# A change to a kernel

A Trainium2 kernel in raw Bass. Each change is traced through the code before it is run; then its result is given, and at the end why.

## The inputs

From the reference program:

~~~python
kernel_name = 'mk_conv_attn_hybrid_d2_conv_nchw256_r2_97eb2b'
~~~

The reference program's inputs, by name, type and shape:

~~~text
x: float32 [16, 128, 32, 32]
L0_conv_gamma: float32 [128]
L0_conv_beta: float32 [128]
L0_conv_run_mean: float32 [128]
L0_conv_run_var: float32 [128]
L0_conv_qkv_w: float32 [384, 128]
L0_conv_qkv_b: float32 [384]
L0_conv_out_w: float32 [128, 128]
L0_conv_out_b: float32 [128]
L1_attn_kln_weight: float32 [8, 1, 16]
L1_attn_kln_bias: float32 [8, 1, 16]
L1_attn_vln_weight: float32 [8, 1, 16]
L1_attn_vln_bias: float32 [8, 1, 16]
L1_ffn_gate_w: float32 [128, 8]
L1_ffn_gate_b: float32 [8]
L1_ffn_W1: float32 [8, 128, 256]
L1_ffn_b1: float32 [8, 256]
L1_ffn_W2: float32 [8, 256, 128]
L1_ffn_b2: float32 [8, 128]
~~~

## The kernel

This version passes the check below. Parts that the changes do not touch are left out, as marked.

~~~python
from contextlib import ExitStack
import concourse.bass as bass
from concourse import mybir
P = 128
EPS_BN = 1e-5
EPS_LN = 1e-5
EPS_HEAD = 1e-5
ALU = mybir.AluOpType
ACT = mybir.ActivationFunctionType
AX = mybir.AxisListType
F32 = mybir.dt.float32
BF16 = mybir.dt.bfloat16
I32 = mybir.dt.int32
U32 = mybir.dt.uint32
class Linear:
    def __init__(self, pair, multiples, scratch, scale=1, plus=0):
        self.pair, self.multiples, self.scratch, self.scale, self.plus = pair, multiples, scratch, scale, plus
# ... lines 18 to 26 left out
    def count(self, eng):
        if self.plus == 0:
            return self.multiples[self.scale]
        eng.reg_add(self.scratch, self.multiples[self.scale], self.plus)
        return self.scratch
def number(n):
    return n.value() if isinstance(n, Linear) else n
def conv_attention_hybrid_kernel(
# ... lines 35 to 44 left out
    L1_attn_kln_weight: bass.AP,
    L1_attn_kln_bias: bass.AP,
    L1_attn_vln_weight: bass.AP,
    L1_attn_vln_bias: bass.AP,
    L1_ffn_gate_w: bass.AP,
    L1_ffn_gate_b: bass.AP,
    L1_ffn_W1: bass.AP,
    L1_ffn_b1: bass.AP,
    L1_ffn_W2: bass.AP,
    L1_ffn_b2: bass.AP,
    out: bass.AP,
):
    B, C, IMH, IMW = x.shape
    N = IMH * IMW
    BLK = N // P
    NH = 4
    HD = C // NH
# ... lines 62 to 64 left out
    NG = C // G16
    E, _, HID = L1_ffn_W1.shape
    HC = HID // P
    TOKENS = B * N
    TILE = 2 * P
    CAP = TOKENS + TILE
    UNROLL = 8
    DEPTH = 4
    TILES = -(-(2 * TOKENS // TILE + E - 1) // UNROLL) * UNROLL
    ROUNDS = TILES // UNROLL
    SPARE = TILES - 2 * TOKENS // TILE
    MOST = TOKENS // TILE
    WAT, DAT, ROW = C, C + E, C + 2 * E
# ... lines 78 to 88 stand in the diff
    SHARED.update({
        "q0": (1, 1), "k0": (2, 1), "q1": (4, 1), "k1": (5, 1), "v0": (6, 1), "v1": (7, 1),
        "proj0": (8, -1), "proj1": (11, -1), "zT0": (19, -1), "zT1": (20, -1),
        "gram": (29, -1), "usum": (30, -1),
# ... lines 93 to 97 left out
    def in_range(lag, pair, p):
        return not isinstance(pair, int) or 0 <= 2 * pair + p + lag < B
    def image(lag, pair, p):
        return 2 * (pair + (p + lag) // 2) + (p + lag) % 2, pair + (p + lag) // 2, (p + lag) % 2
    def turn(name, pair, p):
        bank = BANK[name]
        mine = [n for n in ORDER if BANK[n] == bank]
        if isinstance(pair, int):
            it = 2 * pair + p
            done = sum(in_range(SHARED[n][1], 0, k) for k in range(FIRST, it) for n in mine)
            return done + sum(in_range(SHARED[n][1], 0, it) for n in mine[:mine.index(name)])
        before = sum(in_range(SHARED[n][1], 0, k) for k in range(FIRST, LOOP_FROM) for n in mine)
        return 2 * len(mine) * pair + (before + len(mine) * (p - LOOP_FROM) + mine.index(name))
    def at_quarter(q, pair, p):
        return [n for n in ORDER if SHARED[n][0] == q and in_range(SHARED[n][1], pair, p)]
    def iterations(eng, body):
        for it in range(FIRST, LOOP_FROM):
            body(it // 2, it % 2)
        multiples = {m: eng.alloc_register(f"pair_times_{m}") for m in SCALES}
        scratch = eng.alloc_register("wait_value")
        with eng.Fori(LOOP_FROM // 2, LOOP_FROM // 2 + LOOP_PAIRS) as register:
# ... lines 119 to 123 left out
        for it in range(LOOP_FROM + 2 * LOOP_PAIRS, LAST + 1):
            body(it // 2, it % 2)
    def positive(value):
        return not isinstance(value, int) or value > 0
    def count(eng, value):
        return value.count(eng) if isinstance(value, Linear) else value
# ... lines 130 to 141 left out
    with ctx:
        def sb(name, shape, dt=F32):
            return ctx.enter_context(nc.sbuf_tensor(name, shape, dt))
        def sem(name):
            return ctx.enter_context(nc.semaphore(name))
        POOL_HEADS = 2
        t2_dram = nc.dram_tensor("t2_scratch", [B, P, BLK, C], F32, kind="Internal").ap()
        sorted_dram = nc.dram_tensor("sorted_scratch", [E * CAP + SPARE * TILE, ROW], F32, kind="Internal").ap()
        y_dram = nc.dram_tensor("y_scratch", [2 * TOKENS, C], F32, kind="Internal").ap()
        ident = sb("ident", [P, P])
# ... lines 152 to 177 left out
        pad_row = sb("pad_row", [P, ROW])
# ... lines 179 to 190 left out
        v_sb = sb("v_sb", [P, 2, BLK, C])
# ... lines 192 to 199 left out
        t1 = sb("t1", [P, BLK, C])
        stats = sb("stats", [P, 2, BLK, 6])
        mv = sb("mv", [P, 2, BLK, 2])
        rstd = sb("rstd", [P, 2, 3, BLK])
# ... lines 204 to 210 stand in the diff
        usum = sb("usum_sb", [P, 1])
        udiag = sb("udiag", [P, P])
        kvw = sb("kvw", [P, 5, P])
        kcc = sb("kcc", [P, 1])
# ... lines 215 to 229 stand in the diff
        ring = probs[:, :, :].rearrange("p s n -> p (s n)")
        w1 = ring[:, 0:E * HID].rearrange("p (e i) -> p e i", e=E)
        w2 = ring[:, E * HID:2 * E * HID].rearrange("p (e j c) -> p e j c", e=E, j=HC)
        b2 = ring[:, 2 * E * HID:2 * E * HID + E * C].rearrange("p (e c) -> p e c", e=E)
        tables = ring[:, 2 * E * HID + E * C:]
        hid = [ring[:, (14 + i) * 512:(15 + i) * 512].rearrange("p (j n) -> p j n", j=HC) for i in (0, 1)]
        z_rows = [pairs[:, i, 0:2 * ROW].rearrange("p (k c) -> p k c", k=2)
# ... lines 237 to 242 left out
        b2_tile = [rest[:, i // 2, TILE + i % 2 * C:TILE + (i % 2 + 1) * C] for i in range(4)]
        b1_tile = sb("b1_tile", [P, 2, HC])
        w_tile = sb("w_tile", [P, UNROLL, 2])
        d_tile = sb("d_tile", [P, UNROLL, 2], U32)
        t2_all = stacks[:, :, :, :, :].rearrange("p i a h n -> p (i a h n)").bitcast(F32)\
            .rearrange("p (b k c) -> p b k c", b=B, k=BLK)
        y_in = [[ring[:, (2 * i + c) * 512:(2 * i + c + 1) * 512].rearrange("p (k c) -> p k c", c=C)
                 for c in (0, 1)] for i in range(4)]
        outT = [ring[:, (8 + i) * 512:(9 + i) * 512] for i in range(4)]
        bank = [ctx.enter_context(nc.psum_tensor(f"bank{i}", [P, 512], F32)) for i in range(8)]
# ... lines 253 to 269 left out
        stacked1 = [[sem(f"stacked1_{i}_{h}") for h in range(NH)] for i in (0, 1)]
# ... lines 271 to 293 left out
        z2_ready = sem("z2_ready")
# ... lines 295 to 298 left out
        ss_ready = sem("ss_ready")
# ... lines 300 to 312 left out
        cw_ready = sem("cw_ready")
        t2_stored = sem("t2_stored")
        prefix_step = sem("prefix_step")
        slot_step = sem("slot_step")
# ... lines 317 to 323 stand in the diff
        t2_loaded = sem("t2_loaded")
        z_loaded = [sem(f"z_loaded{i}") for i in range(DEPTH)]
        zT_ps = sem("zT_ps")
        zT_tile_ready = sem("zT_tile_ready")
# ... lines 328 to 350 left out
        def _(sp):
# ... lines 352 to 379 left out
            def iteration(pair, p):
                if in_range(1, pair, p):
                    b, pr, par = image(1, pair, p)
# ... lines 383 to 395 left out
                    for h in range(NH):
                        src = slice(HD * h, HD * h + HD)
                        for r in range(2):
                            rows = slice(2 * HD * r, 2 * HD * r + 2 * HD)
                            sp.dma_start(qs1[rows, par, h, :],
                                         part[src, r, 0, :].unsqueeze(1).broadcast_to([HD, 2, N]))\
                              .then_inc(stacked1[par][h], 16)
                            sp.dma_start(ks1[rows, par, h, :], part[src, 0:2, 1, :])\
                              .then_inc(stacked1[par][h], 16)
                    sp.wait_ge(low_ready, count(sp, 4 * b + 4))
                    apart(sp, 4 * b + 4)
                    for h in range(NH):
                        src = slice(HD * h, HD * h + HD)
                        sp.dma_start(qs2[0:2 * HD, par, h, :], part[src, 0:3:2, 0, :])\
                          .then_inc(stacked2[par], 16)
                        for g, k in enumerate((2, 0)):
                            sp.dma_start(ks2[g:2 * HD:2, par, h, :], part[src, k, 1, :])\
                              .then_inc(stacked2[par], 16)
                if in_range(0, pair, p):
                    b, _, _ = image(0, pair, p)
                    if positive(2 * b):
# ... lines 417 to 419 left out
                if in_range(-2, pair, p):
                    b, _, _ = image(-2, pair, p)
                    sp.wait_ge(t2_ready, count(sp, 2 * b + 2))
                    apart(sp, 2 * b + 2)
                    sp.dma_start(t2_dram[number(b)], t2[:, :, :]).then_inc(t2_stored, 16)
            iterations(sp, iteration)
            sp.wait_ge(probs_used, 8 * B)
            sp.wait_ge(table_step, TABLE_STEPS)
            for e in range(E):
                end = sp.value_load(region_end[0:1, e:e + 1], min_val=0, max_val=E * CAP)
                for i in range(TILE // P):
                    sp.dma_start(sorted_dram[bass.ds(end + i * P, P), :], pad_row[:, :]).then_inc(pads_in, 16)
            sp.dma_start(w1, L1_ffn_W1.rearrange("e c h -> c e h")).then_inc(experts_in, 16)
            sp.dma_start(w2, L1_ffn_W2.rearrange("e (j p) c -> p e j c", p=P)).then_inc(experts_in, 16)
# ... lines 434 to 440 stand in the diff
                if positive(t - DEPTH + 1):
                    sp.wait_ge(zT_ps, t - DEPTH + 1)
                    sp.wait_ge(d_tile_ready, t - DEPTH + 1)
                first = sp.value_load(tile_row[0:1, bass.ds(t, 1)], min_val=0, max_val=E * CAP + (SPARE - 1) * TILE)
                sp.dma_start(z_rows[i % DEPTH],
                             sorted_dram[bass.ds(first, TILE), :].rearrange("(k p) c -> p k c", p=P))\
# ... lines 447 to 449 left out
            sp.wait_ge(exp_done, 64 * B)
            sp.wait_ge(t2_stored, 16 * B)
            with sp.Fori(1, B // 2 + 1) as r:
                for i in range(UNROLL):
                    load_rows(r, i)
                sp.dma_start(t2_all[:, bass.ds(2 * r - 2, 2), :, :],
                             t2_dram[bass.ds(2 * r - 2, 2)].rearrange("b p k c -> p b k c"))\
                  .then_inc(t2_loaded, 16)
            with sp.Fori(B // 2 + 1, ROUNDS) as r:
# ... lines 459 to 462 left out
            STEPS2 = B // 2
            def load_y(r, i):
                half = i % 2
                if positive(4 * r):
                    sp.wait_ge(outT_ps, 4 * r + i - 3)
                for c in (0, 1):
                    first = (2 * r + i // 2) * N + (c * TOKENS + half * HALF)
                    sp.dma_start(y_in[i][c], y_dram[bass.ds(first, HALF), :].rearrange("(k p) c -> p k c", p=P))\
# ... lines 471 to 487 left out
        def _(pool):
            g = nc.gpsimd
            g.memset(ident[:, :], 0.0).then_inc(pool_const, 1)
# ... lines 491 to 503 left out
            for e in range(E):
                g.memset(rank_w[:, e:e + 1], float(E - e)).then_inc(pool_const, 1)
            g.memset(u[:, :, C:C + 1], 1.0).then_inc(pool_const, 1)
            g.memset(tri[:, :], 1.0).then_inc(pool_const, 1)
            g.memset(emask[:, :, :], 1.0).then_inc(pool_const, 1)
            g.memset(pad_row[:, 0:DAT], 0.0).then_inc(pool_const, 1)
            g.memset(pad_row[:, DAT:ROW], float(4 * TOKENS)).then_inc(pool_const, 1)
# ... lines 511 to 515 left out
            for e in range(E):
                g.memset(region[:, e:e + 1], float(e * CAP)).then_inc(pool_const, 1)
# ... lines 518 to 524 left out
            g.tensor_scalar(bn_tmp[:, 0:1], bn[:, 3:4], EPS_BN, 1.0, ALU.add, ALU.mult).then_inc(bn_step, 1)
            pool.wait_ge(bn_step, 1)
            g.tensor_tensor(bn_tmp[:, 1:2], bn_tmp[:, 0:1], power[:, 0, 0:1], ALU.pow).then_inc(bn_step, 1)
            def split_ml(b, c):
                half, which = c // 2, c % 2
# ... lines 530 to 534 left out
                g.tensor_tensor(rest[:, c % 2, :], raw[:, c % 2, :], part[:, 0, which, cols], ALU.subtract)\
# ... lines 536 to 538 left out
                g.tensor_scalar(part[:, 1, which, cols], rest[:, c % 2, :], 1.0, 0.0, ALU.mult, ALU.add)\
# ... lines 540 to 542 left out
                g.tensor_tensor(part[:, 2, which, cols], rest[:, c % 2, :], part[:, 1, which, cols],
                                ALU.subtract).then_inc(low_ready, 1)
            def deviations(b, which):
                step = rstd_step[which]
                pool.wait_ge(mv_ready[which], count(pool, b + 1))
                apart(pool, b + 1)
                r = rstd[:, which, :, :]
                g.tensor_scalar(r[:, 0, :], mv[:, which, :, 1], EPS_LN, 1.0, ALU.add, ALU.mult)\
# ... lines 551 to 555 left out
                apart(pool, 4 * b + 2)
                g.tensor_tensor(r[:, 2, :], mv[:, which, :, 0], r[:, 1, :], ALU.mult).then_inc(step, 1)
                pool.wait_ge(step, count(pool, 4 * b + 3))
                apart(pool, 4 * b + 3)
# ... lines 560 to 575 stand in the diff
                apart(pool, 8 * b + 4 * half + 4)
                g.tensor_tensor(a, a, rden[:, :], ALU.mult).then_inc(norm_step, 1)
# ... lines 578 to 583 stand in the diff
                if positive(8 * b + s):
                    pool.wait_ge(probs_used, count(pool, 8 * b + s))
                    apart(pool, b)
                first = 8 * (s % 2)
                g.tensor_tensor(pairs[:, 0:POOL_HEADS, :], probs[:, first:first + POOL_HEADS, :],
                                probs[:, first + 4:first + 4 + POOL_HEADS, :], ALU.add).then_inc(pairs_pool, 1)
            def iteration(pair, p):
                for q in range(QUARTERS):
                    s, j = divmod(q, 4)
                    lag, before_s = step_before(s)
                    if j == 1 and in_range(lag, pair, p):
                        add_pairs(image(lag, pair, p)[0], before_s)
                    if in_range(1, pair, p):
                        b, _, _ = image(1, pair, p)
                        if q == 2:
                            _, prp, parp = image(0, pair, p)
                            if positive(prp + 1):
# ... lines 601 to 604 left out
                                apart(pool, prp)
                        if q in (2, 3, 4, 6):
                            split_ml(b, (2, 3, 4, 6).index(q))
                    if in_range(-2, pair, p):
# ... lines 609 to 617 stand in the diff
                            norm(b, 1)
                        if q == 13:
                            deviations(b, 0)
                        if q == 18:
# ... lines 622 to 625 left out
                        if q == 22:
                            pool.wait_ge(ss_ready, count(pool, b + 1))
                            apart(pool, b + 1)
                            g.tensor_scalar(ss16[:, 1, :], ss16[:, 0, :], 1.0 / (G16 - 1), 0.0, ALU.mult, ALU.add)\
# ... lines 630 to 634 left out
                        if q == 26:
                            pool.wait_ge(rs_step, count(pool, 2 * b + 2))
                            apart(pool, 2 * b + 2)
                            g.tensor_tensor(grouped(u[:, :, 0:C]), grouped(d16[:, :, :]), wide16(rs16[:, 1, :]),
                                            ALU.mult).then_inc(u_ready, 1)
                    if q == 26 and in_range(0, pair, p):
                        norm(image(0, pair, p)[0], 0)
# ... lines 642 to 657 left out
        def _(act):
# ... lines 659 to 664 left out
            def piece(name, pair, p):
                b, _, par = image(SHARED[name][1], pair, p)
                if name[:4] == "mrow":
                    s = int(name[4:])
                    half, h = (1, s) if s < 4 else (0, s - 4)
                    ps = from_shared(name, pair, p)
                    a.activation(qs2[64:66, par, h, half * HALF:(half + 1) * HALF], ps[64:66, :], ACT.Copy)\
                     .then_inc(mrow_ready, 1)
                elif name in ("q0", "k0", "q1", "k1"):
                    which, half = "qk".index(name[0]), int(name[1])
                    ps = from_shared(name, pair, p)
                    if name == "q0":
                        _, prp, parp = image(0, pair, p)
                        if positive(prp + 1):
# ... lines 679 to 682 left out
                    a.activation(part[:, 0, which, half * HALF:(half + 1) * HALF], ps[:, :], ACT.Identity,
                                 bias=bqk[:, which:which + 1]).then_inc(high_ready, 1)
                    c = 2 * half + which
                    if positive(4 * b + c - 1):
                        act.wait_ge(rest_ready, count(act, 4 * b + c - 1))
                    a.activation(raw[:, c % 2, :], ps[:, :], ACT.Identity,
                                 bias=bqk[:, which:which + 1]).then_inc(raw_ready, 1)
                elif name in ("v0", "v1"):
                    half = int(name[1])
                    ps = from_shared(name, pair, p)
                    a.activation(v_sb[:, par, 4 * half:4 * half + 4, :].rearrange("p k c -> p (k c)"), ps[:, :],
                                 ACT.Copy).then_inc(v_ready, 1)
                elif name[:4] == "proj":
                    half = int(name[4])
                    ps = from_shared(name, pair, p)
                    if positive(2 * b):
                        act.wait_ge(t2_ready, count(act, 2 * b))
                    a.activation(t1[:, 4 * half:4 * half + 4, :].rearrange("p k c -> p (k c)"), ps[:, :],
                                 ACT.Copy).then_inc(t1_ready, 1)
                elif name[:2] == "zT":
                    half = int(name[2])
                    ps = from_shared(name, pair, p)
                    a.activation(zT[:, half * HALF:(half + 1) * HALF], ps[:, :], ACT.Copy)\
                     .then_inc(zT_ready, 1)
# ... lines 707 to 712 stand in the diff
                     .then_inc(z2T_ready, 1)
            def normalise(b, which, src, dst, done):
                act.wait_ge(rstd_step[which], count(act, 4 * b + 4))
                for k in range(BLK):
                    a.activation(dst[:, k, :], src[:, k, :], ACT.Identity, bias=rstd[:, which, 0, k:k + 1],
                                 scale=rstd[:, which, 1, k:k + 1]).then_inc(done, 1)
            def out_of_psum(b, half):
                act.wait_ge(probs_used, count(act, 8 * b + 4 * half + 4))
                if half == 0 and positive(2 * b):
                    act.wait_ge(t1_ready, count(act, 2 * b))
                a.activation(avn[:, half * HALF:(half + 1) * HALF], av_ps[:, :], ACT.Copy).then_inc(av_out, 1)
                if positive(2 * b + half):
                    act.wait_ge(norm_step, count(act, 2 * b + half))
                a.activation(rden[:, :], den_ps[:, :], ACT.Copy).then_inc(av_out, 1)
            def iteration(pair, p):
                for q in range(QUARTERS):
                    s, j = divmod(q, 4)
                    if q == 4 and in_range(-1, pair, p):
                        out_of_psum(image(-1, pair, p)[0], 1)
                    if q == 20 and in_range(0, pair, p):
                        out_of_psum(image(0, pair, p)[0], 0)
                    if in_range(0, pair, p):
                        b, _, par = image(0, pair, p)
                        for t in (2 * j, 2 * j + 1):
                            tile = 64 * b + 8 * s + t
                            if t == 0:
                                if positive(8 * b + s - 1):
                                    act.wait_ge(probs_used, count(act, 8 * b + s - 1))
                            act.wait_ge(st_ready, count(act, tile + 1))
                            a.activation(probs[:, 8 * (s % 2) + t, :], st_ps[t % 2][:, :], ACT.Exp,
                                         scale=float(C) ** -0.5).then_inc(exp_done, 1)
                    for name in at_quarter(q, pair, p):
                        piece(name, pair, p)
                    if q == 0 and in_range(-1, pair, p):
                        b, _, _ = image(-1, pair, p)
# ... lines 748 to 757 stand in the diff
                        b, _, _ = image(-1, pair, p)
                        act.wait_ge(d_ready, count(act, b + 1))
                        a.activation(sq16[:, :, :], d16[:, :, :], ACT.Square).then_inc(sq_ready, 1)
                    if q == 13 and in_range(-2, pair, p):
                        b, _, _ = image(-2, pair, p)
                        act.wait_ge(lsub_ready, count(act, b + 1))
                        a.activation(lg[:, 1, :, :], lg[:, 0, :, :], ACT.Exp).then_inc(gexp_ready, 1)
            iterations(act, iteration)
            def hidden(r, i):
# ... lines 767 to 769 left out
                if positive(t - 1):
# ... lines 771 to 774 left out
            def weighted(r, i):
# ... lines 776 to 778 left out
                if positive(r):
# ... lines 780 to 783 left out
            act.wait_ge(v_ready, 2 * B)
            act.wait_ge(t1_ready, 2 * B)
# ... lines 786 to 805 left out
        def _(dve):
# ... lines 807 to 809 left out
            v.tensor_copy(identb[:, :], ident[:, :]).then_inc(dve_const, 1)
            v.tensor_scalar(kb_n[:, :], kcol[:, 1:2], float(N), None, ALU.mult).then_inc(dve_const, 1)
            for par in range(2):
                v.memset(ks2[64:66, par, :, :], 1.0).then_inc(ones_rows, 1)
# ... lines 814 to 819 left out
            v.tensor_tensor(bn_scale[:, :], bn_tmp[:, 1:2], bn[:, 0:1], ALU.mult).then_inc(bn_step, 1)
            dve.wait_ge(bn_step, 3)
            v.tensor_tensor(bn_tmp[:, 0:1], bn_scale[:, :], bn[:, 2:3], ALU.mult).then_inc(bn_step, 1)
# ... lines 823 to 849 left out
            def layer_stats(b, which, src, half):
                blocks = range(4 * half, 4 * half + 4)
                for k in blocks:
                    v.bn_stats(stats[:, which, k, :], src[:, k, :]).then_inc(stats_done[which], 1)
                if half == 1:
                    dve.wait_ge(stats_done[which], count(dve, BLK * b + BLK))
# ... lines 856 to 858 left out
                    m.then_inc(mv_ready[which], 1)
            def piece(name, pair, p):
                b, _, par = image(SHARED[name][1], pair, p)
                if name == "gram":
                    ps = from_shared(name, pair, p)
                    v.tensor_copy(usum[:, :], ps[:, C:C + 1]).then_inc(kv_step, 1)
                    dve.wait_ge(kv_step, count(dve, 6 * b + 1))
                    v.tensor_scalar(udiag[:, :], ident[:, :], usum[:, :], None, ALU.mult).then_inc(udiag_ready, 1)
                    v.tensor_scalar(kvw[:, 0, :], ps[:, 0:C], kcol[:, 0:1], None, ALU.mult).then_inc(kv_step, 1)
                    v.scalar_tensor_tensor(kcc[:, :], usum[:, :], kcol[:, 0:1], kb_n[:, :], ALU.mult, ALU.add)\
                     .then_inc(kv_step, 1)
                elif name[:3] == "t2_":
                    half = int(name[3])
                    ps = from_shared(name, pair, p)
                    if positive(16 * b):
                        dve.wait_ge(t2_stored, count(dve, 16 * b))
                    if positive(BLK * b):
                        dve.wait_ge(z2_ready, count(dve, BLK * b))
                    v.tensor_tensor(t2[:, 4 * half:4 * half + 4, :], ps[:, :].rearrange("p (k c) -> p k c", c=C),
                                    t1[:, 4 * half:4 * half + 4, :], ALU.add).then_inc(t2_ready, 1)
                    dve.wait_ge(t2_ready, count(dve, 2 * b + half + 1))
                    layer_stats(b, 1, t2, half)
                elif name == "logits":
                    ps = from_shared(name, pair, p)
                    pl = ps[:, 0:BLK * E].rearrange("p (k e) -> p k e", e=E)
                    v.tensor_tensor(lg[:, 2, :, :], pl, gate_b[:, :].unsqueeze(1).broadcast_to([P, BLK, E]),
                                    ALU.add).then_inc(lmax_step, 1)
                    dve.wait_ge(lmax_step, count(dve, 2 * b + 1))
                    v.tensor_reduce(lred[:, 0, :], lg[:, 2, :, :], AX.X, ALU.max).then_inc(lmax_step, 1)
                    dve.wait_ge(lmax_step, count(dve, 2 * b + 2))
                    v.tensor_tensor(lg[:, 0, :, :], lg[:, 2, :, :],
                                    lred[:, 0, :].unsqueeze(2).broadcast_to([P, BLK, E]), ALU.subtract)\
                     .then_inc(lsub_ready, 1)
            def kv_product(b, which, pair=None, p=None):
                if which == 0:
                    ps = from_shared("usum", pair, p)
                    dve.wait_ge(kv_step, count(dve, 6 * b + 3))
                    v.scalar_tensor_tensor(kvw[:, 1, :], ps[:, 0:C], kcol[:, 1:2], kvw[:, 0, :],
                                           ALU.mult, ALU.add).then_inc(kv_step, 1)
                elif which == 1:
                    dve.wait_ge(kv_step, count(dve, 6 * b + 4))
                    v.tensor_tensor(kvw[:, 2, :], kvw[:, 1, :], vrow[:, 0, :], ALU.mult).then_inc(kv_step, 1)
                elif which == 2:
                    dve.wait_ge(kv_step, count(dve, 6 * b + 5))
                    v.scalar_tensor_tensor(kvw[:, 3, :], vrow[:, 1, :], kcc[:, :], kvw[:, 2, :],
                                           ALU.mult, ALU.add).then_inc(kv_step, 1)
                else:
                    dve.wait_ge(kv_step, count(dve, 6 * b + 6))
# ... lines 907 to 913 stand in the diff
                ex, pr, pr2 = lg[:, 1, :, :], lg[:, 3, :, :], lg[:, 4, :, :]
                w, sel1, sel2, eq = lg[:, 5, :, :], lg[:, 6, :, :], lg[:, 7, :, :], lg[:, 8, :, :]
                for step in steps:
                    if step == 0:
                        dve.wait_ge(gexp_ready, count(dve, b + 1))
                    else:
                        dve.wait_ge(gate_step, count(dve, 16 * b + step))
                    if step == 0:
                        ins = v.tensor_reduce(lred[:, 1, :], ex, AX.X, ALU.add)
                    elif step == 1:
                        ins = v.reciprocal(lred[:, 2, :], lred[:, 1, :])
                    elif step == 2:
                        ins = v.tensor_tensor(pr, ex, wide(2), ALU.mult)
                    elif step == 3:
                        ins = v.tensor_reduce(lred[:, 3, :], pr, AX.X, ALU.max)
                    elif step == 4:
                        ins = v.tensor_tensor(eq, pr, wide(3), ALU.is_equal)
                    elif step == 5:
                        ins = v.tensor_tensor(w, eq, rank, ALU.mult)
                    elif step == 6:
                        ins = v.tensor_reduce(lred[:, 4, :], w, AX.X, ALU.max)
                    elif step == 7:
                        ins = v.tensor_tensor(sel1, w, wide(4), ALU.is_equal)
                    elif step == 8:
                        ins = v.scalar_tensor_tensor(pr2, sel1, -2.0, pr, ALU.mult, ALU.add)
                    elif step == 9:
                        ins = v.tensor_reduce(lred[:, 5, :], pr2, AX.X, ALU.max)
                    elif step == 10:
                        ins = v.tensor_tensor(eq, pr2, wide(5), ALU.is_equal)
                    elif step == 11:
                        ins = v.tensor_tensor(w, eq, rank, ALU.mult)
                    elif step == 12:
                        ins = v.tensor_reduce(lred[:, 6, :], w, AX.X, ALU.max)
                    elif step == 13:
                        ins = v.tensor_tensor(sel2, w, wide(6), ALU.is_equal)
# ... lines 949 to 955 stand in the diff
                    if k == 0:
                        dve.wait_ge(gate_step, count(dve, 16 * b + 15))
                    else:
                        dve.wait_ge(prefix_step, count(dve, 8 * b + k))
                    v.tensor_tensor(before[:, k + 1, :], before[:, k, :], lg[:, 8, k, :], ALU.add)\
                     .then_inc(prefix_step, 1)
            def slots(b, pair, p):
                ps = from_shared("rank", pair, p)
                if positive(b):
                    dve.wait_ge(base_ready, count(dve, b))
                v.tensor_tensor(slot[:, 0, :, :], ps[:, 0:BLK * E].rearrange("p (k e) -> p k e", e=E),
                                base[:, :].unsqueeze(1).broadcast_to([P, BLK, E]), ALU.add).then_inc(slot_step, 1)
                dve.wait_ge(slot_step, count(dve, 6 * b + 1))
                for c in range(2):
                    v.tensor_tensor(slot[:, 1 + c, :, :], slot[:, 0, :, :], lg[:, 6 + c, :, :], ALU.mult)\
# ... lines 971 to 977 stand in the diff
                ps = from_shared("total", pair, p)
                v.tensor_tensor(base[:, :], base[:, :], ps[:, 0:E], ALU.add).then_inc(base_ready, 1)
                dve.wait_ge(slot_step, count(dve, 6 * b + 4))
                v.tensor_scalar(token[:, :], token[:, :], float(N), None, ALU.add).then_inc(token_ready, 1)
# ... lines 982 to 988 stand in the diff
                    lag, half, h = row_target(s + 1)
                    if in_range(lag, pair, p):
                        b, _, _ = image(lag, pair, p)
                        for kh in range(2):
# ... lines 993 to 997 left out
                    if j < 2 and in_range(lag, pair, p):
                        b, _, _ = image(lag, pair, p)
                        g = 8 * b + 4 * half + h
                        if j == 0:
# ... lines 1002 to 1005 left out
                            if positive(g - 1):
                                dve.wait_ge(mrow_ready, count(dve, g - 1))
                            v.tensor_scalar(negm[:, h % 2, :, 0], rowm[:, h % 2, :], -1.0, None, ALU.mult)\
                             .then_inc(max_step, 1)
                        else:
                            dve.wait_ge(max_step, count(dve, 2 * g + 2))
                            v.scalar_tensor_tensor(negm[:, h % 2, :, 1], rowm[:, h % 2, :], -1.0,
                                                   negm[:, h % 2, :, 0], ALU.mult, ALU.subtract)\
                             .then_inc(negm_ready, 1)
                    lag, before_s = step_before(s)
                    if j == 1 and in_range(lag, pair, p):
                        add_pairs(image(lag, pair, p)[0], before_s)
                    if q == 0 and in_range(1, pair, p):
                        b, pr, par = image(1, pair, p)
                        dve.wait_ge(x_loaded, count(dve, 16 * b + 16))
                        v.tensor_scalar(xn[:, :], x_in[:, :], bn_scale[:, :], bn_shift[:, :],
                                        ALU.mult, ALU.add).then_inc(xn_ready, 1)
                    if q < 3 and in_range(-2, pair, p):
                        kv_product(image(-2, pair, p)[0], q + 1)
                    if q in (5, 6, 7, 8) and in_range(-1, pair, p):
                        reciprocals(image(-1, pair, p)[0], 1, q - 5)
                    if q in (21, 22, 23, 24) and in_range(0, pair, p):
                        reciprocals(image(0, pair, p)[0], 0, q - 21)
                    for name in at_quarter(q, pair, p):
                        piece(name, pair, p)
                    if in_range(-1, pair, p):
                        b, _, _ = image(-1, pair, p)
# ... lines 1033 to 1036 left out
                        if q == 18:
# ... lines 1038 to 1041 left out
                            v.tensor_scalar(gsum[:, 1, :], gsum[:, 0, :], 1.0 / G16, None, ALU.mult)\
                             .then_inc(gsum_ready, 1)
                        if q == 21:
                            dve.wait_ge(sq_ready, count(dve, b + 1))
                            v.tensor_reduce(ss16[:, 0, :], sq16[:, :, :].rearrange("p k (g d) -> p (k g) d", d=G16),
                                            AX.X, ALU.add).then_inc(ss_ready, 1)
# ... lines 1048 to 1051 left out
                            dve.wait_ge(rs_step, count(dve, 2 * b + 1))
                            v.reciprocal(rs16[:, 1, :], rs16[:, 0, :]).then_inc(rs_step, 1)
                        if q == 31:
                            kv_product(b, 0, pair, p)
# ... lines 1056 to 1062 stand in the diff
                            slots(b, pair, p)
                        if q == 24:
                            slot_numbers(b, pair, p)
            iterations(dve, iteration)
            steps = [0]
            def then(ins):
                steps[0] += 1
                ins.then_inc(table_step, 1)
                dve.wait_ge(table_step, steps[0])
            dve.wait_ge(probs_used, 8 * B)
            dve.wait_ge(base_ready, B)
# ... lines 1074 to 1085 left out
            then(v.tensor_tensor(sums, emask[:, :, :], tiles_of.unsqueeze(1).broadcast_to([P, E, E]), ALU.mult))
# ... lines 1087 to 1090 left out
            then(v.tensor_tensor(passed, passed, tiles_of.unsqueeze(1).broadcast_to([P, TILES, E]), ALU.mult))
            then(v.tensor_reduce(work[1], passed, AX.X, ALU.add))
            then(v.tensor_tensor(work[2], tile_no[:, :], work[1], ALU.subtract))
            then(v.tensor_scalar(work[1], work[0], float(CAP), None, ALU.mult))
# ... lines 1095 to 1102 left out
            def prepare(r, i):
# ... lines 1104 to 1109 left out
                v.tensor_copy(w_tile[:, i, :].unsqueeze(2), cols[:, :, bass.ds(e + WAT, 1)]).then_inc(w_tile_ready, 1)
                v.tensor_copy(d_tile[:, i, :].unsqueeze(2), cols[:, :, bass.ds(e + DAT, 1)]).then_inc(d_tile_ready, 1)
# ... lines 1112 to 1125 left out
            def add_bias(r, i):
# ... lines 1127 to 1131 left out
                v.tensor_tensor(y_sum[i % 2], bank[4 + i % 2][:, 0:TILE].rearrange("p (k c) -> p k c", k=2),
                                b2_tile[i % 4].unsqueeze(1).broadcast_to([P, 2, C]), ALU.add).then_inc(y_sum_ready, 1)
            dve.wait_ge(experts_in, 48)
            dve.wait_ge(low_ready, 4 * B)
# ... lines 1136 to 1145 left out
            dve.wait_ge(t2_loaded, 16 * (B // 2))
# ... lines 1147 to 1159 left out
        def _(pe):
            t_ = nc.tensor
            pe.wait_ge(weights_in, 16 * N_WEIGHT_DMAS)
            pe.wait_ge(pool_const, POOL_CONSTS)
            for j in range(3):
                t_.transpose(bank[j][:, 0:P], wload[:, j, :], ident[:, :]).then_inc(wT_ps, 1)
            t_.transpose(bank[3][:, 0:P], woload, ident[:, :]).then_inc(wT_ps, 1)
            t_.transpose(bank[4][:, 0:E * HC], b1_rows, ident[0:E * HC, 0:E * HC]).then_inc(wT_ps, 1)
# ... lines 1168 to 1170 left out
            def piece(name, pair, p):
                b, _, par = image(SHARED[name][1], pair, p)
                bk = BANK[name]
                ps = shared_ps[bk]
                if name in ("q0", "k0", "q1", "k1"):
                    which, half = "qk".index(name[0]), int(name[1])
                    pe.wait_ge(xn_ready, count(pe, b + 1))
                    free_shared(name, pair, p)
                    last = t_.matmul(ps[:, :], wqkvT[:, which, :, :].rearrange("p n d -> p (n d)"),
                                     xn[:, half * HALF:(half + 1) * HALF], start=True, stop=True)
                elif name in ("v0", "v1"):
                    free_shared(name, pair, p)
                    half = int(name[1])
                    for i in range(4):
                        k = 4 * half + i
                        last = t_.matmul(ps[:, i * C:(i + 1) * C], xn[:, k * P:(k + 1) * P],
                                         wqkvT[:, 2, :, :].rearrange("p n d -> p (n d)"), start=True, stop=True)
                elif name[:4] == "mrow":
# ... lines 1189 to 1192 left out
                    for i in range(4):
                        last = t_.matmul(ps[64:66, i * P:(i + 1) * P], negm[:, h % 2, i, :], identb[:, :],
                                         start=True, stop=True)
                elif name[:4] == "proj":
# ... lines 1197 to 1200 left out
                    for i in range(4):
                        k = 4 * half + i
                        o = ps[:, i * C:(i + 1) * C]
                        t_.matmul(o, avn[:, k * P:(k + 1) * P], woT[:, :], start=True, stop=False)
                        last = t_.matmul(o, x_res[:, k * P:(k + 1) * P], ident[:, :], start=False, stop=True)
                elif name[:2] == "zT":
# ... lines 1207 to 1209 left out
                    for i in range(4):
                        last = t_.transpose(ps[:, i * P:(i + 1) * P], z[:, 4 * half + i, :], ident[:, :])
                elif name == "gram":
                    pe.wait_ge(u_ready, count(pe, b + 1))
                    free_shared(name, pair, p)
                    for k in range(BLK):
                        last = t_.matmul(ps[:, 0:C + 1], u[:, k, 0:C], u[:, k, :],
                                         start=(k == 0), stop=(k == BLK - 1))
                elif name == "usum":
                    pe.wait_ge(udiag_ready, count(pe, b + 1))
                    free_shared(name, pair, p)
                    last = t_.matmul(ps[:, 0:C], ones[:, :], udiag[:, :], start=True, stop=True)
                elif name[:3] == "t2_":
# ... lines 1223 to 1226 left out
                    for i in range(4):
                        k = 4 * half + i
                        last = t_.matmul(ps[:, i * C:(i + 1) * C], zT[:, k * P:(k + 1) * P], bd[:, :],
                                         start=True, stop=True)
                elif name[:3] == "z2T":
                    half = int(name[3])
# ... lines 1233 to 1239 stand in the diff
                    t_.matmul(ps[:, 0:BLK * E], tri[:, :], lg[:, 8, :, :].rearrange("p k e -> p (k e)"),
                              start=True, stop=False)
                    last = t_.matmul(ps[:, 0:BLK * E], ones[:, :],
                                     before[:, 0:BLK, :].rearrange("p k e -> p (k e)"), start=False, stop=True)
                elif name == "total":
                    free_shared(name, pair, p)
                    last = t_.matmul(ps[:, 0:E], ones[:, :], before[:, BLK, :], start=True, stop=True)
                elif name == "logits":
                    pe.wait_ge(z2T_ready, count(pe, 2 * b + 2))
                    free_shared(name, pair, p)
                    for k in range(BLK):
                        last = t_.matmul(ps[:, k * E:(k + 1) * E], z2T[:, k * P:(k + 1) * P], gate_w[:, :],
                                         start=True, stop=True)
                last.then_inc(shared_ready[bk], 1)
            def free_shared(name, pair, p):
# ... lines 1255 to 1257 left out
                b = image(SHARED[prev_name][1], prev_pair, prev_p)[0]
                if prev_name in ("q0", "k0", "q1", "k1"):
                    pe.wait_ge(raw_ready, count(pe, 4 * b + 2 * int(prev_name[1]) + "qk".index(prev_name[0]) + 1))
# ... lines 1261 to 1296 left out
            def iteration(pair, p):
                for q in range(QUARTERS):
                    s, j = divmod(q, 4)
                    if in_range(0, pair, p):
                        b, pr, par = image(0, pair, p)
                        half = s // 4
                        for t in (2 * j, 2 * j + 1):
# ... lines 1304 to 1309 left out
                            if s == 0 and t == 0:
                                pe.wait_ge(stacked2[par], count(pe, 16 * STACK2_DMAS * (pr + 1)))
# ... lines 1312 to 1318 left out
                    if in_range(lag, pair, p):
                        b, pr, par = image(lag, pair, p)
                        if half == 0 and j == 0:
                            pe.wait_ge(stacked1[par][h], count(pe, 16 * STACK1_DMAS * (pr + 1)))
# ... lines 1323 to 1331 left out
                    if in_range(lag, pair, p) and j > 0:
                        b, _, par = image(lag, pair, p)
                        half, slot = sv // 4, 8 * (sv % 2)
                        first, last_kb = 2 * (sv % 4), 2 * (sv % 4) + 1
                        if j < 3:
# ... lines 1337 to 1342 left out
                            for h in range(NH):
                                rows = slice(HD * h, HD * h + HD)
# ... lines 1345 to 1359 left out
            def turn_rows(r, i):
# ... lines 1361 to 1364 left out
                for k in range(2):
                    last = t_.transpose(bank[2 + i % 2][:, k * P:(k + 1) * P], z_rows[i % DEPTH][:, k, 0:C], ident[:, :])
                last.then_inc(zT_ps, 1)
            def up(r, i):
# ... lines 1369 to 1373 left out
                for j in range(HC):
                    last = t_.matmul(bank[i % 2][:, j * TILE:(j + 1) * TILE], w1_tile[i % 2][:, j * P:(j + 1) * P],
                                     zT_tile[i % 2], start=True, stop=True)
                last.then_inc(hid_ps, 1)
            def down(r, i):
# ... lines 1379 to 1383 left out
                for k in range(2):
                    for j in range(HC):
                        last = t_.matmul(bank[4 + i % 2][:, k * P:(k + 1) * P], hid[i % 2][:, j, k * P:(k + 1) * P],
                                         w2[:, bass.ds(e, 1), j, :].rearrange("p a c -> p (a c)"),
                                         start=(j == 0), stop=(j == HC - 1))
                last.then_inc(y_ps, 1)
# ... lines 1390 to 1406 left out
            def turn_out(r, i):
# ... lines 1408 to 1411 left out
                for k in range(4):
                    last = t_.transpose(bank[i % 2][:, k * P:(k + 1) * P], y_in[i][0][:, k, :], ident[:, :])
                last.then_inc(outT_ps, 1)
# ... lines 1415 to 1442 left out
~~~

## The check

Each version is built for the chip and then run in the instruction-level simulator with its race detector on. The run must end, and the outputs must be finite and agree with the reference within bounds. A version can fail by a data race, a semaphore race, a deadlock, NaN or inf, wrong values, a read of memory that it has not written, or a refusal by the build. The simulator fills memory that was never written with NaN and refuses most reads of bytes that still belong to an earlier tile.

## Change 1, to the kernel above

~~~diff
--- before.py
+++ after.py
@@ -78,11 +78,11 @@
     assert TOKENS % TILE == 0 and UNROLL == 2 * DEPTH and ROUNDS > B // 2
     assert C == P and HD == 32 and N == 1024 and B % 2 == 0
     STEPS, QUARTERS = 8, 32
-    FIRST, LAST = -1, B + 1
-    LOOP_FROM, LOOP_PAIRS = 2, (B - 4) // 2
+    FIRST, LAST = -1, B + 2
+    LOOP_FROM, LOOP_PAIRS = 4, (B - 6) // 2
     x_v = x.rearrange("b c h w -> b c (h w)")
     out_v = out.rearrange("b c h w -> b c (h w)")
-    SCALES = (2, 4, 8, 12, 16, 26, 28, 32, 64, 128, 192, 512)
+    SCALES = (2, 4, 8, 12, 16, 26, 28, 32, 64, 128, 192, 256)
     SHARED = {}
     for s in range(STEPS):
         SHARED[f"mrow{s}"] = (4 * s + 2, 0 if s < 4 else 1)
@@ -204,7 +204,6 @@
         z = sb("z", [P, BLK, C])
         gsum = sb("gsum", [P, 2, BLK * NG])
         d16 = sb("d16", [P, BLK, C])
-        sq16 = sb("sq16", [P, BLK, C])
         ss16 = sb("ss16", [P, 3, BLK * NG])
         rs16 = sb("rs16", [P, 2, BLK * NG])
         u = sb("u", [P, BLK, C + 1])
@@ -215,15 +214,15 @@
         bd = sb("bd", [P, P])
         zT = sb("zT", [P, N])
         t2 = sb("t2", [P, BLK, C])
-        rows = sb("rows", [P, BLK, ROW])
-        z2 = rows[:, :, 0:C]
+        rows = sb("rows", [P, 2, BLK, ROW])
         z2T = sb("z2T", [P, N])
+        sq16 = z2T[:, :].rearrange("p (k c) -> p k c", c=C)
         lg = sb("lg", [P, 9, BLK, E])
         lred = sb("lred", [P, 7, BLK])
         before = sb("before", [P, BLK + 1, E])
         slot = sb("slot", [P, 3, BLK, E])
         slot_of = sb("slot_of", [P, 2, BLK])
-        slot_idx = sb("slot_idx", [P, 2 * BLK], U32)
+        slot_idx = sb("slot_idx", [P, 2, 2 * BLK], U32)
         wload = probs[:, 0:3, 0:C]
         woload = probs[:, 3, 0:C]
         b1_rows = probs[0:E * HC, 4, 0:P]
@@ -317,7 +316,7 @@
         idx_ready = sem("idx_ready")
         token_ready = sem("token_ready")
         base_ready = sem("base_ready")
-        scattered = sem("scattered")
+        scattered = [sem(f"scattered{i}") for i in (0, 1)]
         table_step = sem("table_step")
         pads_in = sem("pads_in")
         experts_in = sem("experts_in")
@@ -434,7 +433,8 @@
             sp.dma_start(b2, L1_ffn_b2.rearrange("(a e) c -> a e c", a=1).broadcast_to([P, E, C]))\
               .then_inc(experts_in, 16)
             sp.wait_ge(pads_in, 16 * (E + SPARE) * (TILE // P))
-            sp.wait_ge(scattered, 32 * BLK * B)
+            for i in range(2):
+                sp.wait_ge(scattered[i], 32 * BLK * (B // 2))
             sp.wait_ge(xn_ready, B)
             def load_rows(r, i):
                 t = r * UNROLL + i
@@ -560,16 +560,16 @@
                 g.tensor_scalar(r[:, 0, :], r[:, 2, :], -1.0, 0.0, ALU.mult, ALU.add).then_inc(step, 1)
                 pool.wait_ge(step, count(pool, 4 * b + 4))
                 apart(pool, 4 * b + 4)
-            def scatter(b, which):
+            def scatter(b, par, which):
                 pool.wait_ge(idx_ready, count(pool, b + 1))
                 apart(pool, b)
                 pool.wait_ge(slot_step, count(pool, 6 * b + 6))
                 apart(pool, b)
                 for n in which:
                     g.indirect_dma_start(
-                        out=sorted_dram, out_offset=bass.IndirectOffsetOnAxis(ap=slot_idx[:, n:n + 1], axis=0),
-                        in_=rows[:, n % BLK, :], in_offset=None, bounds_check=E * CAP - 1, oob_is_err=False)\
-                     .then_inc(scattered, 16)
+                        out=sorted_dram, out_offset=bass.IndirectOffsetOnAxis(ap=slot_idx[:, par, n:n + 1], axis=0),
+                        in_=rows[:, par, n % BLK, :], in_offset=None, bounds_check=E * CAP - 1, oob_is_err=False)\
+                     .then_inc(scattered[par], 16)
             def norm(b, half):
                 a = avn[:, half * HALF:(half + 1) * HALF]
                 pool.wait_ge(rden_ready, count(pool, 8 * b + 4 * half + 4))
@@ -578,6 +578,7 @@
                 pool.wait_ge(norm_step, count(pool, 2 * b + half + 1))
                 apart(pool, 2 * b + half + 1)
                 g.tensor_scalar(a, a, bv[:, :], 1.0, ALU.add, ALU.mult).then_inc(norm_done, 1)
+            SCATTERS = (9, 10, 11, 12, 14, 15, 16, 19)
             def add_pairs(b, s):
                 pool.wait_ge(exp_done, count(pool, 64 * b + 8 * s + 8))
                 apart(pool, b)
@@ -609,9 +610,10 @@
                         b, _, _ = image(-2, pair, p)
                         if q == 4:
                             deviations(b, 1)
-                        if q >= 27:
-                            scatter(b, range(3 * (q - 27), min(3 * (q - 27) + 3, 2 * BLK)) if q < 31
-                                    else range(12, 2 * BLK))
+                    if q in SCATTERS and in_range(-3, pair, p):
+                        b, _, par = image(-3, pair, p)
+                        i = SCATTERS.index(q)
+                        scatter(b, par, range(2 * i, 2 * i + 2))
                     if in_range(-1, pair, p):
                         b, _, _ = image(-1, pair, p)
                         if q == 8:
@@ -707,6 +709,8 @@
                 elif name[:3] == "z2T":
                     half = int(name[3])
                     ps = from_shared(name, pair, p)
+                    if positive(b + 1):
+                        act.wait_ge(ss_ready, count(act, b + 1))
                     if positive(2 * b):
                         act.wait_ge(lmax_step, count(act, 2 * b))
                     a.activation(z2T[:, half * HALF:(half + 1) * HALF], ps[:, :], ACT.Copy)\
@@ -748,10 +752,10 @@
                         act.wait_ge(xres_loaded, count(act, 16 * b + 16))
                         a.activation(x_res[:, :], x_res[:, :], ACT.Identity, bias=bo[:, :]).then_inc(xr_ready, 1)
                     if q == 6 and in_range(-2, pair, p):
-                        b, _, _ = image(-2, pair, p)
-                        if positive(32 * BLK * b):
-                            act.wait_ge(scattered, count(act, 32 * BLK * b))
-                        normalise(b, 1, t2, z2, z2_ready)
+                        b, pr, _ = image(-2, pair, p)
+                        if positive(32 * BLK * pr):
+                            act.wait_ge(scattered[p], count(act, 32 * BLK * pr))
+                        normalise(b, 1, t2, rows[:, p, :, 0:C], z2_ready)
                     if q == 16 and in_range(-1, pair, p):
                         normalise(image(-1, pair, p)[0], 0, t1, z, z_ready)
                     if q == 20 and in_range(-1, pair, p):
@@ -907,7 +911,7 @@
                     v.tensor_tensor(kvw[:, 4, :], kvw[:, 3, :], headmask[:, :], ALU.mult).then_inc(bd_ready, 1)
                     dve.wait_ge(bd_ready, count(dve, 2 * b + 1))
                     v.tensor_tensor(bd[:, :], kvw[:, 4, :], ident[:, :], ALU.add).then_inc(bd_ready, 1)
-            def gate(b, steps):
+            def gate(b, par, steps):
                 def wide(r):
                     return lred[:, r, :].unsqueeze(2).broadcast_to([P, BLK, E])
                 rank = rank_w[:, :].unsqueeze(1).broadcast_to([P, BLK, E])
@@ -949,7 +953,7 @@
                     elif step == 14:
                         ins = v.tensor_tensor(eq, sel1, sel2, ALU.add)
                     else:
-                        ins = v.tensor_tensor(rows[:, :, WAT:DAT], pr, eq, ALU.mult)
+                        ins = v.tensor_tensor(rows[:, par, :, WAT:DAT], pr, eq, ALU.mult)
                     ins.then_inc(gate_step, 1)
             def prefix(b, blocks):
                 for k in blocks:
@@ -971,7 +975,7 @@
                      .then_inc(slot_step, 1)
                 if positive(b):
                     dve.wait_ge(token_ready, count(dve, b))
-                v.scalar_tensor_tensor(rows[:, :, DAT:ROW], lg[:, 7, :, :], float(TOKENS),
+                v.scalar_tensor_tensor(rows[:, p, :, DAT:ROW], lg[:, 7, :, :], float(TOKENS),
                                        token[:, :].unsqueeze(2).broadcast_to([P, BLK, E]), ALU.mult, ALU.add)\
                  .then_inc(slot_step, 1)
             def slot_numbers(b, pair, p):
@@ -982,7 +986,7 @@
                 for c in range(2):
                     v.tensor_reduce(slot_of[:, c, :], slot[:, 1 + c, :, :], AX.X, ALU.add).then_inc(slot_step, 1)
                 dve.wait_ge(slot_step, count(dve, 6 * b + 6))
-                v.tensor_copy(slot_idx[:, :], slot_of[:, :, :].rearrange("p c k -> p (c k)")).then_inc(idx_ready, 1)
+                v.tensor_copy(slot_idx[:, p, :], slot_of[:, :, :].rearrange("p c k -> p (c k)")).then_inc(idx_ready, 1)
             def iteration(pair, p):
                 for q in range(QUARTERS):
                     s, j = divmod(q, 4)
@@ -1056,7 +1060,7 @@
                     if in_range(-2, pair, p):
                         b, _, _ = image(-2, pair, p)
                         if 14 <= q < 20:
-                            gate(b, range(3 * (q - 14), min(3 * (q - 14) + 3, 16)))
+                            gate(b, p, range(3 * (q - 14), min(3 * (q - 14) + 3, 16)))
                         if q in (20, 21):
                             prefix(b, range(4 * (q - 20), 4 * (q - 20) + 4))
                         if q == 23:
@@ -1233,7 +1237,7 @@
                     pe.wait_ge(z2_ready, count(pe, BLK * b + 4 * half + 4))
                     free_shared(name, pair, p)
                     for i in range(4):
-                        last = t_.transpose(ps[:, i * P:(i + 1) * P], z2[:, 4 * half + i, :], ident[:, :])
+                        last = t_.transpose(ps[:, i * P:(i + 1) * P], rows[:, par, 4 * half + i, 0:C], ident[:, :])
                 elif name == "rank":
                     pe.wait_ge(prefix_step, count(pe, 8 * b + 8))
                     free_shared(name, pair, p)
~~~

### Trace

1. The hunks in order.
 - FIRST/LAST become -1 and B+2. LOOP_FROM becomes 4, LOOP_PAIRS (B-6)//2, and SCALES trades 512 for 256.
 - The `sq16` buffer goes and returns as a view of `z2T`.
 - `rows` and `slot_idx` gain a parity dimension, and `z2` goes.
 - `scattered` becomes two semaphores, and SP waits for both.
 - `scatter` takes `par` and moves to lag -3, quarters 9 to 19, two DMAs each.
 - The ACT z2T piece gains a wait on `ss_ready`.
 - ACT z2 writes `rows[:, p, :, 0:C]` after `scattered[p]`.
 - DVE gate, slots and slot_numbers write by parity. PE z2T reads by parity.

2. Loop range. Before, the loop covered it = 2 .. B-3. Now it covers 4 .. 4+(B-6)-1 = B-3, and the unrolled tail runs B-2 .. B+2. `in_range` returns True for a register pair, so every lag must be valid there. Lag -3 gives images 1 .. B-6 and lag 1 gives 5 .. B-2, all inside 0 .. B-1. `turn` adds `before`, summed over range(-1, 4), and `len(mine) * (p - LOOP_FROM)` with 2·len·pair. At pair 2, p 0 that is `before` exactly, the same as the integer form. At it = B+2 only lag -3 is in range (image B-1), and the printed work is guarded by `in_range`.

3. Image arithmetic. `image(-3, pair, p)`: for p=0, (-3)//2 = -2 and (-3)%2 = 1, so b = 2·pair-3 and par 1. For p=1, b = 2·pair-2 and par 0. Gate, slots and z2 work on lag -2, where par = p, and b has the parity of p. So image b always uses half b%2, in the writers and in the scatter alike.

4. Do the semaphore counts fit? Each image issues 8 quarters × 2 = 16 DMAs, n = 0..15, each adding 16: 256 = 32·BLK. ACT waits `scattered[p]` for 256·pr, with b = 2·pr+p. Image 0: no wait. Image 2: 256, which is image 0's total. Image 3: 256 on the other semaphore. Image B-1: 256·(B/2-1). SP at the end asks 256·B/2 on each. The totals agree.

5. Can DMAs of a later image fill the count early? The Trainium skill's page on DMA warns that two DMAs in flight on one semaphore let partial completions add up. Here the value waited for is the total of all same-parity DMAs so far. Image b's own scatters need `idx_ready` b+1, which follows z2 of b, which follows this wait. Nothing can fill the count early. The odd image's DMAs in flight land on the other semaphore, which is why the split is needed.

6. Register scale. 32·BLK·pr has scale 256, present in SCALES. The only printed user of 512 was 32·BLK·b with b = 2·pair+.., now gone. `idx_ready` uses scale 2, `slot_step` 12, `ss_ready` 2; all listed.

7. Are `rows` and `slot_idx` overwritten while a scatter reads them? z2 of image b at it = b+2, q 6 waits for image b-2's DMAs in full. Then `z2_ready` → PE transpose → `z2T_ready` → logits → `lsub_ready` → exp → `gexp_ready` → gate step 0 → step 15 writes WAT:DAT. `slots` and `slot_numbers` follow on DVE behind waits. So all three columns groups and `slot_idx[:, p, :]` come after image b-2's reads.

8. Are the scattered bytes complete? Pool waits `idx_ready` b+1 and `slot_step` 6b+6. The DAT:ROW write is among the slot steps that DVE waited for before the index copy. Columns 0:C come in through the chain of step 7. The WAT write is gate step 15, at q 19 (range(15, 16)), issued ahead of the prefix, slots and index copy on DVE. Pool's waits name later increments of the same strictly FIFO engine. Since `prefix` then goes through several waited DVE steps, PE's rank matmul and `from_shared` before the copy, the write is far behind; the scatter is now also nearly an iteration later.

9. Is a deadlock possible? z2 of image b at it = b+2 needs scatter b-2, issued by Pool at it = b+1, q 9..19. Pool there needs `idx_ready` for b-2, which DVE issues at it = b, q 24. Everything points backwards. The first scatter is image 0 at it = 3, after DVE's it = 2, and the last is B-1 at it = B+2, needed by SP only after its iterations.

10. The `sq16` alias. z2T is [P, 1024]; 8×128 is 1024, so the shape fits. ACT writes sq16 for image it-1 at q 20. Can PE's logits of image it-2 still be reading z2T? ACT at q 13 waited `lsub_ready` for it-2, which DVE raises after reading the logits bank. That closes the overwrite. At it = 1 no image at lag -2 exists, so nothing is read.

11. The other direction: DVE reduces sq16 of image it-1 at q 21 and raises `ss_ready`. The z2T piece of image b waits `ss_ready` b+1. With image b at it = b+2 (the gate at q 14 needs its logits in that iteration), the latest sq16 was image b's, at it = b+1. So the count covers exactly the last reader. At it = B+1, b = B-1, wait B: reached at it = B. Also sq16 of b+1 comes at q 20 of b+2, after ACT's wait on `lsub_ready` at q 13, so z2T is not clobbered before logits read it. This closes too.

12. Do concurrent scatters of images b and b+1 collide in `sorted_dram`? Slots come from `base` plus rank, distinct per token and expert; 16 DMAs of one image were already unordered. Pads go to rows from `region_end`, past the scattered ones, so the later last scatter is disjoint from them, and SP waits for both semaphores before reading.

13. Space: rows grow by 8·(128+2E)·4 = 4096+64E bytes, slot_idx by 64, and sq16 frees 4096. Net is 64E+64 bytes, a few hundred; the total cannot be formed. The operands `rows[:, par, k, 0:C]` for PE, `slot_idx[:, par, n:n+1]` and `rows[:, par, n % BLK, :]` are plain SBUF slices with the old partition span.

14. Left-out lines (93-97, 130-141 with `apart`, 1255-1257) hide the z2T quarter and the Pool helper; they do not contradict the above. No fault was found. The riskiest new access is ACT's Square into z2T's bytes, closed by `act.wait_ge(lsub_ready, ...)` on one side and the new `act.wait_ge(ss_ready, count(act, b + 1))` on the other. The forecast is that the version passes.

Verdict before the run: it passes the check (chance of passing: 88 in 100).

### Result

The version passed the check.

## Why change 1 passed

A near version failed with a semaphore race:

~~~text
SemaphoreRace: Pool (I-2672) increments semaphore 178:scattered from 3328 to 3344 and is not ordered after Activation (I-5030)'s wait for it >= 3328, which can be met by Pool (I-2556) (incremented it to 3088), Pool (I-2559) (incremented it to 3104), Pool (I-2564) (incremented it to 3120), Pool (I-2567) (incremented it to 3136), Pool (I-2572) (incremented it to 3152), Pool (I-2575) (incremented it to 3168), Pool (I-2580) (incremented it to 3184), Pool (I-2583) (incremented it to 3200), Pool (I-2600) (incremented it to 3216), Pool (I-2603) (incremented it to 3232), Pool (I-2608) (incremented it to 3248), Pool (I-2611) (incremented it to 3264), Pool (I-2616) (incremented it to 3280), Pool (I-26 [cut]
~~~

From that version to this one:

~~~diff
--- before.py
+++ after.py
@@ -83,5 +83,5 @@
     x_v = x.rearrange("b c h w -> b c (h w)")
     out_v = out.rearrange("b c h w -> b c (h w)")
-    SCALES = (2, 4, 8, 12, 16, 26, 28, 32, 64, 128, 192, 512)
+    SCALES = (2, 4, 8, 12, 16, 26, 28, 32, 64, 128, 192, 256)
     SHARED = {}
     for s in range(STEPS):
@@ -317,5 +317,5 @@
         token_ready = sem("token_ready")
         base_ready = sem("base_ready")
-        scattered = sem("scattered")
+        scattered = [sem(f"scattered{i}") for i in (0, 1)]
         table_step = sem("table_step")
         pads_in = sem("pads_in")
@@ -434,5 +434,6 @@
               .then_inc(experts_in, 16)
             sp.wait_ge(pads_in, 16 * (E + SPARE) * (TILE // P))
-            sp.wait_ge(scattered, 32 * BLK * B)
+            for i in range(2):
+                sp.wait_ge(scattered[i], 32 * BLK * (B // 2))
             sp.wait_ge(xn_ready, B)
             def load_rows(r, i):
@@ -569,5 +570,5 @@
                         out=sorted_dram, out_offset=bass.IndirectOffsetOnAxis(ap=slot_idx[:, par, n:n + 1], axis=0),
                         in_=rows[:, par, n % BLK, :], in_offset=None, bounds_check=E * CAP - 1, oob_is_err=False)\
-                     .then_inc(scattered, 16)
+                     .then_inc(scattered[par], 16)
             def norm(b, half):
                 a = avn[:, half * HALF:(half + 1) * HALF]
@@ -752,7 +753,7 @@
                         a.activation(x_res[:, :], x_res[:, :], ACT.Identity, bias=bo[:, :]).then_inc(xr_ready, 1)
                     if q == 6 and in_range(-2, pair, p):
-                        b, _, _ = image(-2, pair, p)
-                        if positive(32 * BLK * (b - 1)):
-                            act.wait_ge(scattered, count(act, 32 * BLK * (b - 1)))
+                        b, pr, _ = image(-2, pair, p)
+                        if positive(32 * BLK * pr):
+                            act.wait_ge(scattered[p], count(act, 32 * BLK * pr))
                         normalise(b, 1, t2, rows[:, p, :, 0:C], z2_ready)
                     if q == 16 and in_range(-1, pair, p):
~~~

The riskiest point is the reuse of a `rows` half. ACT's z2 write for image b must follow all 16 scatters of image b-2, while those of b-1 may be in flight. `.then_inc(scattered[par], 16)` and `act.wait_ge(scattered[p], count(act, 32 * BLK * pr))` keep it right. For image 14, pr is 7, so ACT waits for 1792 on `scattered[0]`: images 0, 2, ... 12 at 256 each. Image 13 increments only `scattered[1]`. The next increments of `scattered[0]` are image 14's own, and Pool reaches them through `idx_ready`, hence after this wait.

The near version had one `scattered` and waited for `32 * BLK * (b - 1)`. The message's 3328 is 256 · 13, which fits image 14. The increments 3088 upward are image 12's, and 3328 to 3344 is the first of image 13's, with nothing ordering it after ACT's wait or after the increments that the wait counts. An image-13 completion could therefore stand in for one of image 12's. The decisive rule is this: an increment that a wait did not count is a semaphore race when it is ordered neither after the wait nor after the increments that the wait counted, and could stand in for one of them. The Trainium skill's DMA page gives the physical reason, early completions of a later DMA filling a shared count.

On a chip. No chip run of this version is shown, and a pass in the simulator leaves that open.

The trace in hindsight. Step 5 decided it: it named the shared count as the danger and the parity split as what removes it, and the near run confirms this. Step 8 is false in "the scatter is now also nearly an iteration later": the start moves from q 27 to q 9 of the next iteration, 14 of 32 quarters, and the end from q 31 to q 19, 20 quarters. Its finding stands. Steps 10 and 11 hold on the printed waits, though the z2T quarter is left out. Step 12's pad placement and step 13's total rest on lines left out. The pass settles these doubts for the simulator only.

To carry over. When double-buffering lets two groups of DMAs be in flight and a wait names only the older group's total, check whether the younger group increments the same semaphore. Then check that the next increment of that semaphore is ordered after the wait or after the increments that the wait counts.
